# A change to a kernel

A Trainium2 kernel in raw Bass. Each change is traced through the code before it is run; then its result is given, and at the end why.

## The inputs

From the reference program:

~~~python
kernel_name = 'mk_adj_preln_d2_adj_r2_9b021c'
_drawn_inputs = setup_inputs
def setup_inputs(seed: int=0):
    np.random.seed(seed)
    _w = jnp.asarray
    def _rec_inputs():
        import jax
        import jax.numpy as jnp
        _gk = jax.random.key(seed)
        x = -0.0005207 + 1.001 * jax.random.normal(jax.random.fold_in(_gk, 1), (8192, 128), jnp.float32)
        _a = jax.random.bernoulli(jax.random.fold_in(_gk, 2), 0.00195312, (8192, 8192))
        _a = jnp.logical_or(_a, jnp.swapaxes(_a, -1, -2))
        _a = jnp.logical_or(_a, jnp.eye(8192, dtype=bool))
        adj = _a.astype(jnp.int32)
        return (x, adj)
    x, adj = _rec_inputs()
    def _L0_gnn_setup():
        import jax, jax.numpy as jnp
        import numpy as np
        N = 4096
        F_IN = 128
        F_OUT = 128
        ALPHA = 0.2
        NEG_BIG = -9000000000000000.0
        key = jax.random.key(seed)
        k1, k2, k3, k4 = jax.random.split(key, 4)
        h = jax.random.normal(k1, (N, F_IN), dtype=jnp.float32)
        adj = jax.random.randint(k2, (N, N), 0, 2, dtype=jnp.int32)
        W = jax.random.normal(k3, (F_IN, F_OUT), dtype=jnp.float32) * (1.414 / np.sqrt(F_IN))
        a = jax.random.normal(k4, (2 * F_OUT, 1), dtype=jnp.float32) * (1.414 / np.sqrt(2 * F_OUT))
        return {'h': h, 'adj': adj, 'W': W, 'a': a}
    _L0_gnn_all = _L0_gnn_setup()
    _L0_gnn_in = {k: v for k, v in _L0_gnn_all.items() if k in ('W', 'a')}
    del _L0_gnn_all
    def _L1_gnn_setup():
        import jax, jax.numpy as jnp
        import numpy as np
        N, D, H = (4096, 128, 128)
        KEEP_RATIO = 0.5
        TEMP = 1.0
        COS_EPS = 0.0001
        NEG = -9000000000000000.0
        def _cos_normalize(x):
            n = jnp.linalg.norm(x, axis=-1, keepdims=True)
            return x / jnp.maximum(n, COS_EPS)
        key = jax.random.key(seed)
        k1, k2, k3, k4 = jax.random.split(key, 4)
        features = jax.random.normal(k1, (N, D), dtype=jnp.float32)
        adj = jax.random.randint(k2, (N, N), 0, 2, dtype=jnp.int32)
        Wq = jax.random.normal(k3, (H, D), dtype=jnp.float32) * 0.001
        Wk = jax.random.normal(k4, (H, D), dtype=jnp.float32) * 0.001
        return {'features': features, 'adj': adj, 'Wq': Wq, 'Wk': Wk}
    _L1_gnn_all = _L1_gnn_setup()
    _L1_gnn_in = {k: v for k, v in _L1_gnn_all.items() if k in ('Wq', 'Wk')}
    del _L1_gnn_all
    return {'x': x, 'adj': adj, 'L0_gnn_W': _L0_gnn_in['W'], 'L0_gnn_a': _L0_gnn_in['a'], 'L1_gnn_Wq': _L1_gnn_in['Wq'], 'L1_gnn_Wk': _L1_gnn_in['Wk']}
def setup_inputs(seed=0):
    import zlib
    import numpy as np
    out = dict(_drawn_inputs(seed))
    spreads = {}
    factors = {}
    for name, (base, spread) in spreads.items():
        noise = np.random.default_rng([zlib.crc32(name.encode()), seed]).standard_normal(out[name].shape)
        drawn = base * np.exp(spread * noise) if base else spread * noise
        out[name] = jnp.asarray(drawn.astype(out[name].dtype))
    for name, factor in factors.items():
        out[name] = (out[name] * factor).astype(out[name].dtype)
    return out
~~~

## The kernel

This version passes the check below. Parts that the changes do not touch are left out, as marked.

~~~python
import numpy as np
import concourse.bass as bass
from concourse import mybir
from contextlib import ExitStack
F32, F16, I32 = mybir.dt.float32, mybir.dt.float16, mybir.dt.int32
ALU = mybir.AluOpType
ACT = mybir.ActivationFunctionType
AX = mybir.AxisListType
N, D, P = 8192, 128, 128
T = N // P
IW = 512
NI = N // IW
NJ = T // 2
STEP = 2048
RING = 4
RING0 = 8
LAG = 3
C0 = 1024
NC0 = N // C0
IT0 = C0 // P
U0 = T // (STEP // C0)
G0 = U0 // RING0
IT1 = IW // P
G1 = T // (STEP // IW) // RING
VW = D + 2
UW = 2 * D + 2
TG = T // 4
X_GROUPS = (0, 2, 4, 8, 12, TG)
LEAD = 7
EPS = 1e-5
ALPHA = 0.2
LIFT = 10.0
LIFT_V = 4.0
BELOW = 1.0 - 2.0 ** -11
EMPTY = 2.0 ** -110
COS_EPS = 1e-4
ZT = 4
UNIT = 64.0
TINY = 1e-30
LN = ("diff", "total", "m2", "dsq", "between", "var", "rstd", "nbias")
EPI0 = ("den", "neg", "elu", "x1", "stats") + LN + ("hi", "lo")
EPI1 = ("some", "max", "recip", "scale", "keep", "kept", "y")
def graph_layers(nc, x, adj, w, wt, a, wqk, out):
    ctx = ExitStack()
    with ctx:
        def sb(name, shape, dt=F32):
            return ctx.enter_context(nc.sbuf_tensor(name, shape, dt))
        def sem(name):
            return ctx.enter_context(nc.semaphore(name))
        a_rows = nc.dram_tensor("a_rows", [T, P], F32, kind="Internal").ap()
        x1_dram = nc.dram_tensor("x1_dram", [P, N], F32, kind="Internal").ap()
        h_dram = nc.dram_tensor("h_dram", [P, N], F32, kind="Internal").ap()
        ident = sb("ident", [P, P])
        a_sb = sb("a_sb", [P, 2])
        wqk_sb = sb("wqk_sb", [P, 2 * D])
        empty_w = sb("empty_w", [P, P])
        v_sum = sb("v_sum", [P, D + 1])
        stats2 = sb("stats2", [P, IT0, 6])
        small = sb("small", [P, 6, T])
        rstd = sb("rstd", [P, T])
# ... lines 61 to 70 left out
        norm = sb("norm", [P, 4, 8])
# ... lines 72 to 75 left out
        q_buf = sb("q_buf", [P, 2, N], F16)
        u_buf = sb("u_buf", [P, T, UW], F16)
# ... lines 78 to 83 left out
        k_buf = v_buf[:, 0:N].bitcast(F16).rearrange("p (s n) -> p s n", s=2)
        xs = q_buf[:, :, :].rearrange("p s n -> p (s n)").bitcast(F32)
        scratch = hl_buf[:, :, :, :].rearrange("p s r n -> p (s r n)").bitcast(F32)
        z_buf = scratch[:, 0:C0]
        e_buf = scratch[:, C0:2 * C0]
        h_buf = scratch[:, 2 * C0:3 * C0]
        vz_ring = scratch[:, 2 * C0:2 * C0 + 2 * ZT * (D + 1)].rearrange("p (r t c) -> p r t c", r=2, t=ZT)
        h_ring = scratch[:, 6 * IW:8 * IW].rearrange("p (r n) -> p r n", r=2)
        ht_ring = scratch[:, 8 * IW:10 * IW].rearrange("p (r n) -> p r n", r=2)
        sq_buf = scratch[:, 10 * IW:12 * IW]
        qk_ring = scratch[:, 12 * IW:16 * IW].rearrange("p (r n) -> p r n", r=2)
        w_ext = scratch[:, 0:VW]
        wt_sb = scratch[:, IW:IW + P]
        stats1 = scratch[:, 2 * IW:2 * IW + 6 * T].rearrange("p (t s) -> p t s", s=6)
        at_sb = scratch[0:T, 15 * IW:15 * IW + P]
        row_word = scratch[0:T, 14 * IW:14 * IW + P]
# ... lines 100 to 103 left out
        bank = ctx.enter_context(nc.psum_tensor("bank", [P, 8, 512], F32))
        s_w = sem("weights_in")
        s_x = [sem(f"x_in{i}") for i in range(len(X_GROUPS) - 1)]
        s_ident = sem("ident_ready")
# ... lines 108 to 135 left out
        s_free = sem("layer0_sums_read")
        s_pre = sem("sums_preset")
        s_ev = sem("epilogue0_vector")
        s_ea = sem("epilogue0_scalar")
        s_x1w = sem("x1_written")
        s_hw = sem("h_written")
        s_hm = [sem("h_in0"), sem("h_in1")]
        s_ht = sem("ht_ready")
        s_htc = sem("ht_copied")
        s_qk = sem("qk_ready")
        s_sq = sem("squares_ready")
        s_n2 = sem("norm_step")
        s_nr = sem("norm_root")
        s_qn = sem("qk_scaled")
        s_qt = sem("qkt_ready")
        s_hi = sem("qk_high")
        s_lo = sem("qk_low")
# ... lines 153 to 164 left out
        def acc0(par, it):
            b, k = 3 * par + it // 3, it % 3
            return bank[:, b, k * (D + 1):(k + 1) * (D + 1)]
        def acc0_group(par, b):
            n = min(3, IT0 - 3 * b)
            return bank[:, 3 * par + b, 0:n * (D + 1)].rearrange("p (n c) -> p n c", n=n)
        def ht_bank(r):
            return bank[:, 6 + r, :]
        def qk_banks(r):
            return bank[:, 2 * r:2 * r + 2, :].rearrange("p b n -> p (b n)")
        def qkt_bank(i):
            return bank[:, 4 + i, :]
        def acc1(par, it):
            return bank[:, 4 + 2 * par + it // 2, (it % 2) * (D + 1):(it % 2 + 1) * (D + 1)]
        def slot(k, dt=F32):
            return ring[:, k, :].bitcast(dt) if dt != F32 else ring[:, k, :]
        def words0(k):
            return slot(k).rearrange("p (b j n) -> p b j n", b=2, j=2)
        def weights0(k, part):
            return slot(k, F16).rearrange("p (b j n s) -> p b j n s", b=2, j=2, s=2)[:, :, :, :, 1 - part]
        def chunks0(chunk):
            for c in range(NC0):
                chunk(c, c % 2)
        def chunks1(chunk):
            for i in range(NI):
                chunk(i, i % 2)
        SN0 = NC0 * G0
        @block.sync
        def _(sp):
            def load_x(i):
                q = slice(X_GROUPS[i] * IW, X_GROUPS[i + 1] * IW)
                sp.dma_start(xs[:, q], x[:, q]).then_inc(s_x[i], 16)
            load_x(0)
            load_x(1)
            sp.dma_start(w_ext[:, 0:D], w).then_inc(s_w, 16)
            sp.dma_start(wt_sb[:, :], wt).then_inc(s_w, 16)
            sp.dma_start(a_sb[:, :], a).then_inc(s_w, 16)
            sp.dma_start(wqk_sb[:, :], wqk).then_inc(s_w, 16)
            for i in range(2, len(X_GROUPS) - 1):
                load_x(i)
            adj_lanes = adj.rearrange("b j p n -> p b j n")
            def load0(c, j, k):
                sp.dma_start(slot(k, I32).rearrange("p (b j n) -> p b j n", b=2, j=1),
                             adj_lanes[:, bass.ds(2 * c, 2), bass.ds(j, 1), :]).then_inc(s_adj[k], 16)
            def load1(i, j, k):
                sp.dma_start(adj_ring[:, k, :].rearrange("p (b j n) -> p b j n", b=1, j=2),
                             adj_lanes[:, bass.ds(i, 1), bass.ds(2 * j, 2), :]).then_inc(s_adj[k], 16)
            for k in range(RING0):
                load0(0, k, k)
            sp.wait_ge(s_word, 2)
            sp.dma_start(a_rows[:, :], row_word).then_inc(s_aw, 16)
            sp.wait_ge(s_aw, 16)
            a_flat = a_rows.rearrange("t p -> (t p)")
            def load_r(c, par):
                row = a_flat[bass.ds(c * C0, C0)].rearrange("(o n) -> o n", o=1)
                sp.dma_start(r_ring[:, par, :], row.to_broadcast([P, C0])).then_inc(s_rin[par], 16)
            load_r(0, 0)
            def load_h(g, r):
                sp.dma_start(h_ring[:, r, :], h_dram[:, bass.ds(g * IW, IW)]).then_inc(s_hm[r], 16)
            def chunk(c, par):
                first = isinstance(c, int) and c == 0
                last = isinstance(c, int) and c == NC0 - 1
                def group(g):
                    for k in range(RING0):
                        sp.wait_ge(s_used, U0 * c + RING0 * (g - 1) + k + 1)
                        load0(c, RING0 * g + k, k)
                if not first:
                    group(0)
                if not last:
                    if not first:
                        sp.wait_ge(s_p, U0 * c)
                    load_r(c + 1, 1 - par)
                with sp.Fori(0, G0 - 2) as h:
                    group(h + 1)
                if last:
                    sp.wait_ge(s_hw, 16 * (NC0 - 1))
                    load_h(0, 0)
                    load_h(1, 1)
                group(G0 - 1)
            chunks0(chunk)
            for k in range(RING):
                sp.wait_ge(s_used, NC0 * U0 - RING0 + k + 1)
                load1(0, k, k)
            with sp.Fori(0, NI // 2 - 2) as gg:
                for r in range(2):
                    sp.wait_ge(s_ht, 2 * gg + r + 1)
                    load_h(2 * gg + r + 2, r)
            sp.wait_ge(s_hw, 16 * NC0)
            for r in range(2):
                sp.wait_ge(s_ht, NI - 3 + r)
                load_h(NI - 2 + r, r)
            def chunk1(i, par):
                first = isinstance(i, int) and i == 0
                def group(g):
                    for k in range(RING):
                        sp.wait_ge(s_m, RING * (G1 * i + g - 1) + k + 1)
                        load1(i, RING * g + k, k)
                if not first:
                    group(0)
                with sp.Fori(0, G1 - 1) as h:
                    group(h + 1)
            chunks1(chunk1)
        @block.gpsimd
        def _(pool):
            nc.gpsimd.memset(ident[:, :], 0.0).then_inc(s_ident, 1)
            pool.wait_ge(s_ident, 1)
            nc.gpsimd.affine_select(out=ident[:, :], in_=ident[:, :], compare_op=ALU.not_equal, fill=1.0,
                                    base=0, pattern=[[-1, P]], channel_multiplier=1).then_inc(s_ident, 1)
            nc.gpsimd.memset(empty_w[:, :], EMPTY).then_inc(s_const, 1)
            nc.gpsimd.memset(u_buf[:, :, D:D + 2], 1.0).then_inc(s_const, 1)
            pool.wait_ge(s_ab, 5)
            nc.gpsimd.partition_all_reduce(ab_top[:, :], ab_max[:, :], P, bass.bass_isa.ReduceOp.max).then_inc(s_top, 1)
        @block.scalar
        def _(act):
            act.wait_ge(s_wa, 1)
            nc.scalar.activation(w_ext[:, D:VW], bank[:, 7, 0:2], ACT.Copy).then_inc(s_wa_sb, 1)
            def copy_h1t(g, start=False):
                act.wait_ge(s_h1t, g + 1)
                if not start:
                    act.wait_ge(s_wh, g - 1)
                nc.scalar.activation(ht_ring[:, g % 2, :], bank[:, g % 2, :], ACT.Relu,
                                     accum_out=h_sums[:, g:g + 1]).then_inc(s_h1c, 1)
            def evac1(g):
                act.wait_ge(s_wh, g + 1)
                for b in range(2):
                    src = bank[:, 2 + 2 * (g % 2) + b, 0:2 * VW].rearrange("p (n c) -> p n c", n=2)
                    ins = nc.scalar.activation(v0[:, 4 * g + 2 * b:4 * g + 2 * b + 2, :], src, ACT.Copy)
                ins.then_inc(s_whc, 1)
            def root1(q):
                act.wait_ge(s_stat, len(LN) * q + LN.index("var") + 1)
                nc.scalar.activation(small[:, 4, 16 * q:16 * q + 16], small[:, 3, 16 * q:16 * q + 16],
                                     ACT.Sqrt).then_inc(s_sd, 1)
# ... lines 297 to 299 left out
            for g in range(TG):
# ... lines 301 to 305 left out
                if g == TG - 4:
                    act.wait_ge(s_ident, 2)
                    nc.scalar.activation(warm[:, :], ident[:, 0:1], ACT.Exp)
            act.wait_ge(s_vsum, 1)
            nc.scalar.activation(v_sum[:, 0:D], bank[:, 6, 0:D], ACT.Copy).then_inc(s_vsum, 1)
            act.wait_ge(s_at, 1)
            act.wait_ge(s_ab, 13)
# ... lines 313 to 316 left out
            def value_high(q):
                act.wait_ge(s_vz, q + 1)
                nc.scalar.activation(v2_tiles[:, ZT * q:ZT * q + ZT, 0:D + 1], vz_ring[:, q % 2, :, :],
                                     ACT.Copy).then_inc(s_vh, 1)
            def preset(par):
                for i in range(3):
                    g = acc0_group(par, i)
                    ins = nc.scalar.activation(g, v_sum[:, :].unsqueeze(1).to_broadcast([P, g.shape[1], D + 1]),
                                               ACT.Copy, scale=EMPTY)
                ins.then_inc(s_pre, 1)
            def epilogue(c, par):
                at = lambda step: len(EPI0) * c + EPI0.index(step) + 1
                def quotient():
                    act.wait_ge(s_ev, at("den"))
                    for it in range(IT0):
                        ins = nc.scalar.activation(z_buf[:, it * P:(it + 1) * P], acc0(par, it)[:, 0:D], ACT.Copy,
                                                   scale=den[:, 0, it:it + 1])
                    ins.then_inc(s_free, 1)
                    if not (isinstance(c, int) and c == NC0 - 1):
                        act.wait_ge(s_free, c + 1)
                        act.nop(nofuse=True)
                        preset(par)
                def exponential():
                    act.wait_ge(s_ev, at("neg"))
                    nc.scalar.activation(e_buf, e_buf, ACT.Exp).then_inc(s_ea, 1)
                def root():
                    act.wait_ge(s_ev, at("x1"))
                    act.dma_start(x1_dram[:, bass.ds(c * C0, C0)], xs[:, bass.ds(c * C0, C0)]).then_inc(s_x1w, 16)
                    act.wait_ge(s_ev, at("var"))
                    nc.scalar.activation(small[:, 4, 0:IT0], small[:, 3, 0:IT0], ACT.Sqrt).then_inc(s_ea, 1)
                def normalised(lo=0, hi=IT0):
                    if lo == 0:
                        act.wait_ge(s_ev, at("nbias"))
                        if not (isinstance(c, int) and c == 0):
                            act.wait_ge(s_hw, 16 * c)
                    act.nop(nofuse=True)
                    for it in range(lo, hi):
                        ins = nc.scalar.activation(h_buf[:, it * P:(it + 1) * P], xs[:, bass.ds(c * C0 + it * P, P)],
                                                   ACT.Relu, bias=nbias[:, it:it + 1], scale=rstd[:, it:it + 1])
                    if hi < IT0:
                        return
                    ins.then_inc(s_ea, 1)
                    act.wait_ge(s_ea, 3 * c + 3)
                    act.dma_start(h_dram[:, bass.ds(c * C0, C0)], h_buf).then_inc(s_hw, 16)
                return quotient, exponential, root, normalised
            def chunk(c, par):
                first = isinstance(c, int) and c == 0
                if first:
                    parts = {2 * q - 3: (lambda q=q: value_high(q)) for q in range(2, T // ZT)}
                    value_high(0)
                    value_high(1)
                    act.wait_ge(s_vsum, 2)
                    preset(1)
                else:
                    parts = dict(zip((5, 9, 13, 17), epilogue(c - 1, 1 - par)))
                for u in range(U0):
                    k = u % RING0
                    act.wait_ge(s_adj[k], 16 * (G0 * c + u // RING0 + 1))
                    act.nop(nofuse=True)
                    nc.scalar.activation(slot(k), slot(k, I32), ACT.Sign).then_inc(s_sg, 1)
                    if u in parts:
                        parts[u]()
            def copy_ht(g, r):
                act.wait_ge(s_ht, g + 1)
                nc.scalar.activation(ht_ring[:, r, :], ht_bank(r), ACT.Copy).then_inc(s_htc, 1)
            chunks0(chunk)
            copy_ht(0, 0)
            copy_ht(1, 1)
            nc.scalar.activation(warm[:, :], ident[:, 0:1], ACT.Exp)
            quotient, exponential, ln_root, normalised = epilogue(NC0 - 1, 1)
            quotient()
            act.wait_ge(s_x1w, 16 * (NC0 - 1))
            def square(g, r):
                act.wait_ge(s_qk, g + 1)
                nc.scalar.activation(sq_buf, qk_banks(r), ACT.Square).then_inc(s_sq, 1)
            def high(g):
                act.wait_ge(s_qt, g + 1)
                act.nop(nofuse=True)
                nc.scalar.activation(q_buf[:, 0, bass.ds(g * IW, IW)], qkt_bank(0), ACT.Copy).then_inc(s_hi, 1)
                nc.scalar.activation(k_buf[:, 0, bass.ds(g * IW, IW)], qkt_bank(1), ACT.Copy).then_inc(s_hi, 1)
            def root(g):
                act.wait_ge(s_n2, 3 * g + 1)
                nc.scalar.activation(norm[:, 1, :], norm[:, 0, :], ACT.Sqrt).then_inc(s_nr, 1)
            def block_of(g, r, head=False):
                root(g)
                square(g + 1, 1 - r)
                copy_ht(g + 2, r)
                if not head:
                    high(g - 1)
# ... lines 406 to 414 left out
            block_of(7, 1)
            act.wait_ge(s_x1w, 16 * NC0)
            with act.Fori(0, NI // 2 - 5) as gg:
                for r in range(2):
# ... lines 419 to 423 left out
            def exps(n, k, halves=(0, 1)):
                for hf in halves:
                    act.wait_ge(s_s, 2 * n + hf + 1)
                    nc.scalar.activation(p_ring[:, k, hf * 1024:(hf + 1) * 1024],
                                         bank[:, 2 * hf:2 * hf + 2, :].rearrange("p b n -> p (b n)"), ACT.Exp,
                                         scale=1.0 / (UNIT * UNIT)).then_inc(s_e, 1)
            def high_part(n, k):
                act.wait_ge(s_m, n + 1)
                nc.scalar.activation(hl_buf[:, 0, k, :], p_ring[:, k, :], ACT.Copy).then_inc(s_ph, 1)
            def epilogue1(i, par):
                at = lambda step: len(EPI1) * i + EPI1.index(step) + 1
                def quotient():
                    act.wait_ge(s_fv, at("scale"))
                    for it in range(IT1):
                        ins = nc.scalar.activation(e_t[:, it * P:(it + 1) * P], acc1(par, it)[:, 0:D], ACT.Copy,
                                                   scale=den[:, 3, it:it + 1])
                    ins.then_inc(s_ofree, 1)
                def store():
                    act.wait_ge(s_fv, at("y"))
                    act.dma_start(out[:, bass.ds(i * IW, IW)], e_y).then_inc(s_out, 16)
                return quotient, store
            def residual(i):
                act.dma_start(e_x1, x1_dram[:, bass.ds(i * IW, IW)]).then_inc(s_fin, 16)
                act.dma_start(e_h, h_dram[:, bass.ds(i * IW, IW)]).then_inc(s_fin, 16)
            def chunk1(i, par):
                first = isinstance(i, int) and i == 0
                parts = {}
                if not first:
                    quotient, store = epilogue1(i - 1, 1 - par)
                    parts = {(1, 1): quotient, (2, 1): store, (2, 2): lambda: residual(i)}
                for g in range(G1):
                    for k in range(RING):
                        n = RING * (G1 * i + g) + k
                        if not (first and g == k == 0):
                            exps(n, k)
                        if not (first and g == k == 0):
                            high_part(n - 1, (k - 1) % RING)
                        if isinstance(g, int) and (g, k) in parts:
                            parts[g, k]()
            exps(0, 0, (0,))
            high(NI - 2)
            exps(0, 0, (1,))
            high(NI - 1)
            residual(0)
            chunks1(chunk1)
            high_part(NI * RING * G1 - 1, RING - 1)
# ... lines 470 to 473 left out
        def _(dve):
            V = nc.vector
            def variance(stats, lo, hi, at, done):
                me, mo = stats[:, lo:hi, 1], stats[:, lo:hi, 4]
                qe, qo = stats[:, lo:hi, 2], stats[:, lo:hi, 5]
                diff, total, sq, var = (small[:, i, lo:hi] for i in range(4))
                V.tensor_tensor(diff, me, mo, ALU.subtract).then_inc(done, 1)
                V.tensor_tensor(total, me, mo, ALU.add).then_inc(done, 1)
                V.tensor_tensor(sq, qe, qo, ALU.add).then_inc(done, 1)
                dve.wait_ge(done, at("m2"))
                V.tensor_tensor(var, diff, diff, ALU.mult).then_inc(done, 1)
                dve.wait_ge(done, at("dsq"))
                V.tensor_scalar(var, var, 0.25, EPS, ALU.mult, ALU.add).then_inc(done, 1)
                dve.wait_ge(done, at("between"))
                V.scalar_tensor_tensor(var, sq, 1.0 / D, var, ALU.mult, ALU.add).then_inc(done, 1)
            def scale_bias(lo, hi, at, done):
                V.reciprocal(rstd[:, lo:hi], small[:, 4, lo:hi]).then_inc(done, 1)
                dve.wait_ge(done, at("rstd"))
                V.scalar_tensor_tensor(nbias[:, lo:hi], small[:, 1, lo:hi], -0.5, rstd[:, lo:hi],
                                       ALU.mult, ALU.mult).then_inc(done, 1)
            def norm1(g):
                if g >= 2:
                    dve.wait_ge(s_h1t, g - 1)
                for k in range(4):
                    t = 4 * g + k
                    ins = V.tensor_scalar(h_ring[:, g % 2, k * P:(k + 1) * P], xs[:, t * P:(t + 1) * P],
                                          rstd[:, t:t + 1], nbias[:, t:t + 1], ALU.mult, ALU.add)
                ins.then_inc(s_h1, 1)
            ln_at = lambda q: (lambda step: len(LN) * q + LN.index(step) + 1)
            def statistics(g):
                if g >= TG:
                    return
                if g in X_GROUPS:
                    dve.wait_ge(s_x[X_GROUPS.index(g)], 16)
                for t in range(4 * g, 4 * g + 4):
                    ins = V.bn_stats(stats1[:, t, :], xs[:, t * P:(t + 1) * P])
                ins.then_inc(s_stats, 1)
            def quarter_variance(q):
                dve.wait_ge(s_stats, 4 * (q + 1))
                variance(stats1, 16 * q, 16 * q + 16, ln_at(q), s_stat)
            def quarter_scales(q):
                dve.wait_ge(s_sd, q + 1)
                scale_bias(16 * q, 16 * q + 16, ln_at(q), s_stat)
# ... lines 517 to 560 left out
            def split_words(word, x, done, first):
                halves = word.bitcast(F16).rearrange("p (n s) -> p n s", s=2)
                V.tensor_scalar(halves[:, :, 1], x, BELOW, None, ALU.mult).then_inc(done, 1)
                dve.wait_ge(done, first)
                V.tensor_tensor(halves[:, :, 0], x, halves[:, :, 1], ALU.subtract).then_inc(done, 1)
# ... lines 566 to 571 left out
            def value_scaled(q):
                if q >= 2:
                    dve.wait_ge(s_vl, q - 1)
                f4 = f_col[:, ZT * q:ZT * q + ZT].unsqueeze(2).to_broadcast([P, ZT, D + 1])
                V.tensor_tensor(vz_ring[:, q % 2, :, :], v0[:, ZT * q:ZT * q + ZT, 0:D + 1], f4,
                                ALU.mult).then_inc(s_vz, 1)
            def value_low(q):
                dve.wait_ge(s_vh, q + 1)
                tiles = v2_tiles[:, ZT * q:ZT * q + ZT, :]
                V.tensor_tensor(tiles[:, :, VW:VW + D + 1], vz_ring[:, q % 2, :, :], tiles[:, :, 0:D + 1],
                                ALU.subtract).then_inc(s_vl, 1)
            def epilogue(c, par):
                at = lambda step: len(EPI0) * c + EPI0.index(step) + 1
                def denominators():
                    dve.wait_ge(s_used, U0 * (c + 1))
                    for b in range(3):
                        g = acc0_group(par, b)
                        ins = V.reciprocal(den[:, 0, 3 * b:3 * b + g.shape[1]], g[:, :, D])
                    ins.then_inc(s_ev, 1)
                def negative():
                    dve.wait_ge(s_free, c + 1)
                    V.tensor_scalar(e_buf, z_buf, 0.0, None, ALU.min).then_inc(s_ev, 1)
                def residual():
                    dve.wait_ge(s_ea, 3 * c + 1)
                    V.scalar_tensor_tensor(z_buf, z_buf, 0.0, e_buf, ALU.max, ALU.add).then_inc(s_ev, 1)
                    dve.wait_ge(s_ev, at("elu"))
                    x1 = xs[:, bass.ds(c * C0, C0)]
                    V.scalar_tensor_tensor(x1, z_buf, -1.0, x1, ALU.add, ALU.add).then_inc(s_ev, 1)
                def moments():
                    dve.wait_ge(s_ev, at("x1"))
                    dve.nop(nofuse=True)
                    for it in range(IT0):
                        ins = V.bn_stats(stats2[:, it, :], xs[:, bass.ds(c * C0 + it * P, P)])
                    ins.then_inc(s_ev, 1)
                    dve.wait_ge(s_ev, at("stats"))
                    variance(stats2, 0, IT0, at, s_ev)
                def scales():
                    dve.wait_ge(s_ea, 3 * c + 2)
                    scale_bias(0, IT0, at, s_ev)
                def split():
                    dve.wait_ge(s_ea, 3 * c + 3)
                    h8 = h_buf.rearrange("p (t f) -> p t f", f=D)
                    hi = u_buf[:, bass.ds(c * IT0, IT0), 0:D]
                    V.tensor_copy(hi, h8).then_inc(s_ev, 1)
                    dve.wait_ge(s_ev, at("hi"))
                    V.tensor_tensor(u_buf[:, bass.ds(c * IT0, IT0), D + 2:UW], h8, hi, ALU.subtract).then_inc(s_ev, 1)
                return denominators, negative, residual, moments, scales, split
            def chunk(c, par):
                first = isinstance(c, int) and c == 0
                if first:
                    parts = {2 * q - 4: (lambda q=q: value_scaled(q)) for q in range(2, T // ZT)}
                    parts |= {2 * q - 3: (lambda q=q: value_low(q)) for q in range(2, T // ZT)}
                    value_scaled(0)
                    value_scaled(1)
                    value_low(0)
                    value_low(1)
                else:
                    parts = dict(zip((3, 7, 10, 11, 15, 19), epilogue(c - 1, 1 - par)))
                dve.wait_ge(s_rin[par], 8 * c + 16 - 8 * par)
                dve.nop(nofuse=True)
                for u in range(U0):
                    k = u % RING0
                    n = U0 * c + u
                    dve.wait_ge(s_sg, n + 1)
                    dve.nop(nofuse=True)
                    for jj in range(2):
                        half = words0(k)[:, :, jj, :]
                        ins = V.scalar_tensor_tensor(half, r_ring[:, par, :].rearrange("p (b n) -> p b n", b=2),
                                                     th_word[:, 2 * u + jj:2 * u + jj + 1], half, ALU.max, ALU.mult)
                    ins.then_inc(s_p, 1)
                    if u in parts:
                        parts[u]()
            chunks0(chunk)
            denominators, negative, residual, moments, scales, split = epilogue(NC0 - 1, 1)
            denominators()
            negative()
            def norms(g):
                dve.wait_ge(s_sq, g + 1)
                V.reduce_sum(norm[:, 0, :], sq_buf.rearrange("p (v f) -> p v f", f=D), AX.X).then_inc(s_n2, 1)
            def scaled(g, r, start=False):
                dve.wait_ge(s_nr, g + 1)
                if not start:
                    dve.wait_ge(s_qt, g - 1)
                V.tensor_scalar(norm[:, 2, :], norm[:, 1, :], COS_EPS, 1.0 / UNIT, ALU.max, ALU.mult).then_inc(s_n2, 1)
                dve.wait_ge(s_n2, 3 * g + 2)
                V.reciprocal(norm[:, 3, :], norm[:, 2, :]).then_inc(s_n2, 1)
                dve.wait_ge(s_n2, 3 * g + 3)
                src = qk_banks(r).rearrange("p (v f) -> p v f", f=D)
                V.tensor_tensor(qk_ring[:, r, :].rearrange("p (v f) -> p v f", f=D), src,
                                norm[:, 3, :].unsqueeze(2).to_broadcast([P, 8, D]), ALU.mult).then_inc(s_qn, 1)
            def low(g):
                for i, buf in enumerate((q_buf, k_buf)):
                    dve.wait_ge(s_hi, 2 * g + i + 1)
                    at = bass.ds(g * IW, IW)
                    V.tensor_tensor(buf[:, 1, at], qkt_bank(i), buf[:, 0, at], ALU.subtract).then_inc(s_lo, 1)
            def block_of(g, r, head=False):
                norms(g)
                if not head:
                    low(g - 2)
                scaled(g, r, start=head)
            block_of(0, 0, head=True)
            residual()
            block_of(1, 1, head=True)
            moments()
            block_of(2, 0)
            scales()
            for g in range(3, 8):
                block_of(g, g % 2)
            split()
            with dve.Fori(0, NI // 2 - 4) as gg:
                for r in range(2):
                    block_of(2 * gg + r + 8, r)
            low(NI - 2)
            def mask(n, k, turn):
                dve.wait_ge(s_e, 2 * n + 2)
                dve.wait_ge(s_adj[k], 16 * (SN0 + turn + 1))
                V.scalar_tensor_tensor(p_ring[:, k, :], adj_ring[:, k, :], 0.0, p_ring[:, k, :],
                                       ALU.is_gt, ALU.mult).then_inc(s_m, 1)
            def low_part(n, k):
                dve.wait_ge(s_ph, n + 1)
                V.tensor_tensor(hl_buf[:, 1, k, :], p_ring[:, k, :], hl_buf[:, 0, k, :],
                                ALU.subtract).then_inc(s_pl, 1)
            def epilogue1(i, par):
                at = lambda step: len(EPI1) * i + EPI1.index(step) + 1
# ... lines 696 to 698 left out
                def factors():
                    dve.wait_ge(s_pv, RING * G1 * (i + 1))
                    V.tensor_scalar(c22(1), s, 0.0, 0.5, ALU.is_gt, ALU.mult).then_inc(s_fv, 1)
                    V.tensor_scalar(c22(0), s, TINY, None, ALU.max).then_inc(s_fv, 1)
                    dve.wait_ge(s_fv, at("max"))
                    V.reciprocal(c4(2), c4(0)).then_inc(s_fv, 1)
                    dve.wait_ge(s_fv, at("recip"))
                    V.tensor_tensor(c4(3), c4(2), c4(1), ALU.mult).then_inc(s_fv, 1)
                    V.tensor_scalar(c4(0), c4(1), -1.0, 1.0, ALU.mult, ALU.add).then_inc(s_fv, 1)
                def kept():
                    dve.wait_ge(s_fv, at("keep"))
                    dve.wait_ge(s_fin, 32 * (i + 1))
                    if not (isinstance(i, int) and i == 0):
# ... lines 712 to 717 left out
                def total():
                    dve.wait_ge(s_fv, at("kept"))
                    dve.wait_ge(s_ofree, i + 1)
                    V.tensor_tensor(e_y, e_y, e_t, ALU.add).then_inc(s_fv, 1)
                return factors, kept, total
            def chunk1(i, par):
                first = isinstance(i, int) and i == 0
                parts = {}
                if not first:
                    factors, kept, total = epilogue1(i - 1, 1 - par)
                    parts = {(0, 3): factors, (1, 1): kept, (1, 3): total}
                for g in range(G1):
                    for k in range(RING):
                        turn = G1 * i + g
                        n = RING * turn + k
                        mask(n, k, turn)
                        if first and g == k == 0:
                            low(NI - 1)
                        else:
                            low_part(n - 1, (k - 1) % RING)
                        if isinstance(g, int) and (g, k) in parts:
                            parts[g, k]()
# ... lines 740 to 744 left out
        def _(pe):
            mm = nc.tensor.matmul
            pe.wait_ge(s_w, 64)
            mm(bank[:, 7, 0:2], wt_sb[:, :], a_sb[:, :], start=True, stop=True).then_inc(s_wa, 1)
            pe.wait_ge(s_ident, 2)
            def transpose(dst, src, done):
                for k in range(4):
                    f = slice(k * P, (k + 1) * P)
                    ins = nc.tensor.transpose(dst[:, f], src[:, f], ident[:, :])
                ins.then_inc(done, 1)
            def t1(g, r, start=False):
                pe.wait_ge(s_h1, g + 1)
                if not start:
                    pe.wait_ge(s_h1c, g - 1)
                transpose(bank[:, r, :], h_ring[:, r, :], s_h1t)
# ... lines 760 to 781 left out
            mm(bank[:, 6, 0:D], h_sums[:, TG:TG + 1].to_broadcast([P, P]), w_ext[:, 0:D],
               start=True, stop=True).then_inc(s_vsum, 1)
            pe.wait_ge(s_ab, 8)
            nc.tensor.transpose(bank[0:T, 7, 0:P], ab_col[:, 0, :], ident[:, :]).then_inc(s_at, 1)
            pe.wait_ge(s_whc, T // 4)
            pe.wait_ge(s_const, 2)
            parts = ((0, 0), (0, 1), (1, 0))
            def t2(g, r, start=False):
                pe.wait_ge(s_hm[r], 8 * (g - r) + 16)
                if not start:
                    pe.wait_ge(s_htc, g - 1)
                transpose(ht_bank(r), h_ring[:, r, :], s_ht)
            def chunk(c, par):
                first = isinstance(c, int) and c == 0
                def group(g, peeled=False):
                    for k in range(RING0):
                        u = RING0 * g + k
                        if peeled and k == 0 and not first:
                            pe.wait_ge(s_pre, c)
                        if first:
                            pe.wait_ge(s_vl, 4 * g + k // 2 + 1)
                        pe.wait_ge(s_p, U0 * c + u + 1)
                        for jj in range(2):
                            j = 2 * u + jj
                            for it in range(IT0):
                                f = slice((it % 4) * P, (it % 4 + 1) * P)
                                for ps, us in parts:
                                    ins = mm(acc0(par, it), weights0(k, ps)[:, it // 4, jj, f],
                                             v2[:, bass.ds((2 * j + us) * VW, D + 1)],
                                             start=False, stop=False, skip_group_check=True)
                        ins.then_inc(s_used, 1)
                if first:
                    pe.wait_ge(s_vsum, 2)
                    for it in range(IT0):
                        mm(acc0(par, it), empty_w[:, :], v_sum[:, :], start=it % 3 == 0, stop=False, skip_group_check=True)
                group(0, peeled=True)
                with pe.Fori(0, G0 - 2) as h:
                    group(h + 1)
                if isinstance(c, int) and c == NC0 - 1:
                    t2(0, 0, True)
                    t2(1, 1, True)
                group(G0 - 1)
            chunks0(chunk)
            def qk(g, r, start=False):
                pe.wait_ge(s_htc, g + 1)
                if not start:
                    pe.wait_ge(s_qn, g - 1)
                for k in range(4):
                    ins = mm(qk_banks(r)[:, k * 2 * D:(k + 1) * 2 * D],
                             ht_ring[:, r, k * P:(k + 1) * P], wqk_sb[:, :], start=True, stop=True)
                ins.then_inc(s_qk, 1)
            def t3(g, r, start=False):
                pe.wait_ge(s_qn, g + 1)
                if not start:
                    pe.wait_ge(s_lo, 2 * g)
                for k in range(4):
                    for i in range(2):
                        v = (2 * k + i) * D
                        ins = nc.tensor.transpose(qkt_bank(i)[:, k * P:(k + 1) * P], qk_ring[:, r, v:v + D], ident[:, :])
                ins.then_inc(s_qt, 1)
            qk(0, 0, True)
            t2(2, 0)
            pe.wait_ge(s_free, NC0)
            qk(1, 1, True)
            qk(2, 0)
            t2(3, 1)
            t3(0, 0, True)
            with pe.Fori(0, NI // 2 - 2) as gg:
                for r in range(2):
                    g = 2 * gg + r + 2
                    qk(g + 1, 1 - r)
                    t2(g + 2, r)
                    t3(g - 1, 1 - r)
            qk(NI - 1, 1)
            t3(NI - 3, 1)
            def scores(i, g, k, start, halves=(0, 1)):
                n = RING * (G1 * i + g) + k
                for hf in halves:
                    if not start:
                        pe.wait_ge(s_e, 2 * (n - 1) + hf + 1)
                    for m in range(2):
                        j = 4 * (RING * g + k) + 2 * hf + m
                        for x, (qs, ks) in enumerate(parts):
                            ins = mm(bank[:, 2 * hf + m, :], q_buf[:, qs, bass.ds(j * P, P)],
                                     k_buf[:, ks, bass.ds(i * IW, IW)], start=(x == 0), stop=(x == 2))
                    ins.then_inc(s_s, 1)
            def values(i, q, k, par, head=False, tail=False):
                n = RING * G1 * i + q
                pe.wait_ge(s_pl, n + 1)
# ... lines 871 to 881 left out
            def chunk1(i, par):
                first = isinstance(i, int) and i == 0
                for k in range(RING):
                    if first and k == 3:
                        pe.wait_ge(s_lo, 2 * NI)
                    if not (first and k == 0):
                        scores(i, 0, k, False)
                    if k >= LAG:
                        values(i, k - LAG, k - LAG, par, head=(k == LAG))
                    elif not first:
                        values(i - 1, RING * G1 - LAG + k, RING - LAG + k, 1 - par, tail=(k == LAG - 1))
                with pe.Fori(0, G1 - 1) as h:
                    for k in range(RING):
                        scores(i, h + 1, k, False)
                        values(i, RING * h + k + RING - LAG, (k - LAG) % RING, par)
            pe.wait_ge(s_lo, 2)
            pe.wait_ge(s_qn, NI - 1)
            scores(0, 0, 0, True, (0,))
# ... lines 900 to 906 left out
def kernel(x, adj, L0_gnn_W, L0_gnn_a, L1_gnn_Wq, L1_gnn_Wk):
    import concourse.bacc as bacc
    from concourse.bass_utils import run_bass_kernel_spmd
    def lanes(m):
        return np.ascontiguousarray(np.asarray(m).reshape(T, P, D).transpose(1, 0, 2).reshape(P, N))
# ... lines 912 to 921 left out
    args = [nc.dram_tensor(n, v.shape, mybir.dt.from_np(v.dtype), kind="ExternalInput").ap() for n, v in arrays.items()]
    args.append(nc.dram_tensor("out", (P, N), F32, kind="ExternalOutput").ap())
# ... lines 924 to 928 left out
~~~

## The check

Each version is built for the chip and then run in the instruction-level simulator with its race detector on. The run must end, and the outputs must be finite and agree with the reference within bounds. A version can fail by a data race, a semaphore race, a deadlock, NaN or inf, wrong values, a read of memory that it has not written, or a refusal by the build. The simulator fills memory that was never written with NaN and refuses most reads of bytes that still belong to an earlier tile.

## Change 1, to the kernel above

~~~diff
--- before.py
+++ after.py
@@ -37,6 +37,7 @@
 ZT = 4
 UNIT = 64.0
 TINY = 1e-30
+W_TOP = 4096.0
 LN = ("diff", "total", "m2", "dsq", "between", "var", "rstd", "nbias")
 EPI0 = ("den", "neg", "elu", "x1", "stats") + LN + ("hi", "lo")
 EPI1 = ("some", "max", "recip", "scale", "keep", "kept", "y")
@@ -51,6 +52,8 @@
         x1_dram = nc.dram_tensor("x1_dram", [P, N], F32, kind="Internal").ap()
         h_dram = nc.dram_tensor("h_dram", [P, N], F32, kind="Internal").ap()
         ident = sb("ident", [P, P])
+        ident16 = sb("ident16", [P, P], F16)
+        w_scale = sb("w_scale", [P, 4])
         a_sb = sb("a_sb", [P, 2])
         wqk_sb = sb("wqk_sb", [P, 2 * D])
         empty_w = sb("empty_w", [P, P])
@@ -88,8 +91,13 @@
         e_buf = scratch[:, C0:2 * C0]
         h_buf = scratch[:, 2 * C0:3 * C0]
         vz_ring = scratch[:, 2 * C0:2 * C0 + 2 * ZT * (D + 1)].rearrange("p (r t c) -> p r t c", r=2, t=ZT)
+        wqk16 = wqk_sb[:, :].bitcast(F16).rearrange("p (s n) -> p s n", s=2)
+        wqk_tmp = scratch[:, 12 * IW:12 * IW + 2 * D]
+        wqk_tmp16 = wqk_tmp.bitcast(F16).rearrange("p (s n) -> p s n", s=2)
         h_ring = scratch[:, 6 * IW:8 * IW].rearrange("p (r n) -> p r n", r=2)
         ht_ring = scratch[:, 8 * IW:10 * IW].rearrange("p (r n) -> p r n", r=2)
+        ht16_ring = ht_ring.bitcast(F16)
+        sq_half = h_ring[:, 0, :].rearrange("p (v f) -> p v f", f=D // 2)
         sq_buf = scratch[:, 10 * IW:12 * IW]
         qk_ring = scratch[:, 12 * IW:16 * IW].rearrange("p (r n) -> p r n", r=2)
         w_ext = scratch[:, 0:VW]
@@ -139,7 +147,10 @@
         s_ea = sem("epilogue0_scalar")
         s_x1w = sem("x1_written")
         s_hw = sem("h_written")
-        s_hm = [sem("h_in0"), sem("h_in1")]
+        s_wsum = sem("wqk_sizes_summed")
+        s_wtop = sem("wqk_top_ready")
+        s_wk = sem("wqk_step")
+        s_nsum = sem("norm_squares_summed")
         s_ht = sem("ht_ready")
         s_htc = sem("ht_copied")
         s_qk = sem("qk_ready")
@@ -170,6 +181,8 @@
             return bank[:, 3 * par + b, 0:n * (D + 1)].rearrange("p (n c) -> p n c", n=n)
         def ht_bank(r):
             return bank[:, 6 + r, :]
+        def ht16_bank(r):
+            return ht_bank(r).bitcast(F16)
         def qk_banks(r):
             return bank[:, 2 * r:2 * r + 2, :].rearrange("p b n -> p (b n)")
         def qkt_bank(i):
@@ -219,8 +232,6 @@
                 row = a_flat[bass.ds(c * C0, C0)].rearrange("(o n) -> o n", o=1)
                 sp.dma_start(r_ring[:, par, :], row.to_broadcast([P, C0])).then_inc(s_rin[par], 16)
             load_r(0, 0)
-            def load_h(g, r):
-                sp.dma_start(h_ring[:, r, :], h_dram[:, bass.ds(g * IW, IW)]).then_inc(s_hm[r], 16)
             def chunk(c, par):
                 first = isinstance(c, int) and c == 0
                 last = isinstance(c, int) and c == NC0 - 1
@@ -236,23 +247,11 @@
                     load_r(c + 1, 1 - par)
                 with sp.Fori(0, G0 - 2) as h:
                     group(h + 1)
-                if last:
-                    sp.wait_ge(s_hw, 16 * (NC0 - 1))
-                    load_h(0, 0)
-                    load_h(1, 1)
                 group(G0 - 1)
             chunks0(chunk)
             for k in range(RING):
                 sp.wait_ge(s_used, NC0 * U0 - RING0 + k + 1)
                 load1(0, k, k)
-            with sp.Fori(0, NI // 2 - 2) as gg:
-                for r in range(2):
-                    sp.wait_ge(s_ht, 2 * gg + r + 1)
-                    load_h(2 * gg + r + 2, r)
-            sp.wait_ge(s_hw, 16 * NC0)
-            for r in range(2):
-                sp.wait_ge(s_ht, NI - 3 + r)
-                load_h(NI - 2 + r, r)
             def chunk1(i, par):
                 first = isinstance(i, int) and i == 0
                 def group(g):
@@ -272,12 +271,25 @@
                                     base=0, pattern=[[-1, P]], channel_multiplier=1).then_inc(s_ident, 1)
             nc.gpsimd.memset(empty_w[:, :], EMPTY).then_inc(s_const, 1)
             nc.gpsimd.memset(u_buf[:, :, D:D + 2], 1.0).then_inc(s_const, 1)
+            pool.wait_ge(s_ident, 2)
+            nc.gpsimd.tensor_copy(ident16[:, :], ident[:, :]).then_inc(s_ident, 1)
+            pool.wait_ge(s_wsum, 1)
+            nc.gpsimd.partition_all_reduce(w_scale[:, 1:2], w_scale[:, 0:1], P,
+                                           bass.bass_isa.ReduceOp.max).then_inc(s_wtop, 1)
             pool.wait_ge(s_ab, 5)
             nc.gpsimd.partition_all_reduce(ab_top[:, :], ab_max[:, :], P, bass.bass_isa.ReduceOp.max).then_inc(s_top, 1)
+            for g in range(NI):
+                pool.wait_ge(s_sq, g + 1)
+                if g:
+                    pool.wait_ge(s_n2, 3 * g - 2)
+                nc.gpsimd.tensor_tensor(sq_half, sq_buf.rearrange("p (v f) -> p v f", f=D)[:, :, 0:D // 2],
+                                        sq_buf.rearrange("p (v f) -> p v f", f=D)[:, :, D // 2:D], ALU.add).then_inc(s_nsum, 1)
         @block.scalar
         def _(act):
             act.wait_ge(s_wa, 1)
             nc.scalar.activation(w_ext[:, D:VW], bank[:, 7, 0:2], ACT.Copy).then_inc(s_wa_sb, 1)
+            act.wait_ge(s_w, 64)
+            nc.scalar.activation(wqk_tmp, wqk_sb[:, :], ACT.Abs, accum_out=w_scale[:, 0:1]).then_inc(s_wsum, 1)
             def copy_h1t(g, start=False):
                 act.wait_ge(s_h1t, g + 1)
                 if not start:
@@ -378,7 +390,7 @@
                         parts[u]()
             def copy_ht(g, r):
                 act.wait_ge(s_ht, g + 1)
-                nc.scalar.activation(ht_ring[:, r, :], ht_bank(r), ACT.Copy).then_inc(s_htc, 1)
+                nc.scalar.activation(ht16_ring[:, r, :], ht16_bank(r), ACT.Copy).then_inc(s_htc, 1)
             chunks0(chunk)
             copy_ht(0, 0)
             copy_ht(1, 1)
@@ -460,6 +472,7 @@
                             high_part(n - 1, (k - 1) % RING)
                         if isinstance(g, int) and (g, k) in parts:
                             parts[g, k]()
+            act.wait_ge(s_hw, 16 * NC0)
             exps(0, 0, (0,))
             high(NI - 2)
             exps(0, 0, (1,))
@@ -616,6 +629,19 @@
                     dve.wait_ge(s_ev, at("hi"))
                     V.tensor_tensor(u_buf[:, bass.ds(c * IT0, IT0), D + 2:UW], h8, hi, ALU.subtract).then_inc(s_ev, 1)
                 return denominators, negative, residual, moments, scales, split
+            def split_wqk():
+                dve.wait_ge(s_wtop, 1)
+                V.tensor_scalar(w_scale[:, 1:2], w_scale[:, 1:2], TINY, 1.0 / W_TOP, ALU.max, ALU.mult).then_inc(s_wk, 1)
+                dve.wait_ge(s_wk, 1)
+                V.reciprocal(w_scale[:, 2:3], w_scale[:, 1:2]).then_inc(s_wk, 1)
+                dve.wait_ge(s_wk, 2)
+                V.tensor_scalar(w_scale[:, 3:4], w_scale[:, 2:3], COS_EPS, None, ALU.mult).then_inc(s_wk, 1)
+                V.tensor_scalar(wqk_tmp16[:, 0, :], wqk_sb[:, :], w_scale[:, 2:3], None, ALU.mult).then_inc(s_wk, 1)
+                dve.wait_ge(s_wk, 4)
+                V.scalar_tensor_tensor(wqk_tmp16[:, 1, :], wqk_sb[:, :], w_scale[:, 2:3], wqk_tmp16[:, 0, :],
+                                       ALU.mult, ALU.subtract).then_inc(s_wk, 1)
+                dve.wait_ge(s_wk, 5)
+                V.tensor_copy(wqk_sb[:, :], wqk_tmp).then_inc(s_wk, 1)
             def chunk(c, par):
                 first = isinstance(c, int) and c == 0
                 if first:
@@ -627,6 +653,8 @@
                     value_low(1)
                 else:
                     parts = dict(zip((3, 7, 10, 11, 15, 19), epilogue(c - 1, 1 - par)))
+                if c == 1:
+                    parts[24] = split_wqk
                 dve.wait_ge(s_rin[par], 8 * c + 16 - 8 * par)
                 dve.nop(nofuse=True)
                 for u in range(U0):
@@ -646,13 +674,13 @@
             denominators()
             negative()
             def norms(g):
-                dve.wait_ge(s_sq, g + 1)
-                V.reduce_sum(norm[:, 0, :], sq_buf.rearrange("p (v f) -> p v f", f=D), AX.X).then_inc(s_n2, 1)
+                dve.wait_ge(s_nsum, g + 1)
+                V.reduce_sum(norm[:, 0, :], sq_half, AX.X).then_inc(s_n2, 1)
             def scaled(g, r, start=False):
                 dve.wait_ge(s_nr, g + 1)
                 if not start:
                     dve.wait_ge(s_qt, g - 1)
-                V.tensor_scalar(norm[:, 2, :], norm[:, 1, :], COS_EPS, 1.0 / UNIT, ALU.max, ALU.mult).then_inc(s_n2, 1)
+                V.tensor_scalar(norm[:, 2, :], norm[:, 1, :], w_scale[:, 3:4], 1.0 / UNIT, ALU.max, ALU.mult).then_inc(s_n2, 1)
                 dve.wait_ge(s_n2, 3 * g + 2)
                 V.reciprocal(norm[:, 3, :], norm[:, 2, :]).then_inc(s_n2, 1)
                 dve.wait_ge(s_n2, 3 * g + 3)
@@ -785,12 +813,17 @@
             nc.tensor.transpose(bank[0:T, 7, 0:P], ab_col[:, 0, :], ident[:, :]).then_inc(s_at, 1)
             pe.wait_ge(s_whc, T // 4)
             pe.wait_ge(s_const, 2)
+            pe.wait_ge(s_ident, 3)
             parts = ((0, 0), (0, 1), (1, 0))
             def t2(g, r, start=False):
-                pe.wait_ge(s_hm[r], 8 * (g - r) + 16)
+                pe.wait_ge(s_ev, len(EPI0) * (g // 2) + EPI0.index("lo") + 1)
                 if not start:
                     pe.wait_ge(s_htc, g - 1)
-                transpose(ht_bank(r), h_ring[:, r, :], s_ht)
+                for part in range(2):
+                    for k in range(4):
+                        ins = nc.tensor.transpose(ht16_bank(r)[:, part * IW + k * P:part * IW + (k + 1) * P],
+                                                  u_buf[:, 4 * g + k, part * (D + 2):part * (D + 2) + D], ident16[:, :])
+                ins.then_inc(s_ht, 1)
             def chunk(c, par):
                 first = isinstance(c, int) and c == 0
                 def group(g, peeled=False):
@@ -827,8 +860,10 @@
                 if not start:
                     pe.wait_ge(s_qn, g - 1)
                 for k in range(4):
-                    ins = mm(qk_banks(r)[:, k * 2 * D:(k + 1) * 2 * D],
-                             ht_ring[:, r, k * P:(k + 1) * P], wqk_sb[:, :], start=True, stop=True)
+                    for x, (hs, ws) in enumerate(parts):
+                        ins = mm(qk_banks(r)[:, k * 2 * D:(k + 1) * 2 * D],
+                                 ht16_ring[:, r, hs * IW + k * P:hs * IW + (k + 1) * P], wqk16[:, ws, :],
+                                 start=(x == 0), stop=(x == 2))
                 ins.then_inc(s_qk, 1)
             def t3(g, r, start=False):
                 pe.wait_ge(s_qn, g + 1)
@@ -839,6 +874,7 @@
                         v = (2 * k + i) * D
                         ins = nc.tensor.transpose(qkt_bank(i)[:, k * P:(k + 1) * P], qk_ring[:, r, v:v + D], ident[:, :])
                 ins.then_inc(s_qt, 1)
+            pe.wait_ge(s_wk, 6)
             qk(0, 0, True)
             t2(2, 0)
             pe.wait_ge(s_free, NC0)
@@ -846,12 +882,10 @@
             qk(2, 0)
             t2(3, 1)
             t3(0, 0, True)
-            with pe.Fori(0, NI // 2 - 2) as gg:
-                for r in range(2):
-                    g = 2 * gg + r + 2
-                    qk(g + 1, 1 - r)
-                    t2(g + 2, r)
-                    t3(g - 1, 1 - r)
+            for g in range(2, NI - 2):
+                qk(g + 1, (g + 1) % 2)
+                t2(g + 2, g % 2)
+                t3(g - 1, (g - 1) % 2)
             qk(NI - 1, 1)
             t3(NI - 3, 1)
             def scores(i, g, k, start, halves=(0, 1)):
~~~

### Trace

1. Hunks in order.
- Constant `W_TOP`; SBUF tensors `ident16` (256 B per partition) and `w_scale` (16 B).
- Views: `wqk16` over `wqk_sb`; `wqk_tmp`/`wqk_tmp16` at scratch words 6144..6400; `ht16_ring` over `ht_ring`; `sq_half` over `h_ring` slot 0, words 3072..3584.
- `s_hm` goes; `s_wsum`, `s_wtop`, `s_wk`, `s_nsum` come. `ht16_bank` is the F16 view of banks 6 and 7.
- Sync loses `load_h` and its waits.
- Pool gains the `ident16` cast, a maximum over `w_scale`, and 16 half-sums into `sq_half`.
- Scalar gains an Abs with a sum, an F16 `copy_ht`, and `act.wait_ge(s_hw, 16 * NC0)`.
- Vector gains `split_wqk` in chunk 1 at u=24; `norms` reads `sq_half`; `scaled` takes its floor from `w_scale[:, 3:4]`.
- PE: `t2` reads `u_buf`, `qk` makes three F16 products, waits on `s_ident` and `s_wk` are added, and the Fori is unrolled.

2. Is `u_buf` written before `t2` reads it? `t2(g)` waits for `len(EPI0) * (g // 2) + EPI0.index("lo") + 1`. EPI0 has 5+8+2=15 names, with "lo" at 14. The printed increments per epilogue are den, neg, elu, x1, stats, six in `variance`, two in `scale_bias`, hi and lo: 15. Chunk c holds tiles 8c..8c+7, which are groups 2c and 2c+1. So g=0,1 wait for 15; g=7 for 60; g=14,15 for 120. The last is the `lo` write of the final `split()`. Columns: hi at 0:128 and lo at `D + 2:UW` = 130:258; `t2` reads 0:128 and 130:258, so the ones columns are skipped.

3. Can that wait close a cycle? `t2(0)` and `t2(1)` sit before group 3 of chunk 7, and split(0) ran in chunk 1 at u=19. `t2(12)` needs 105, from chunk 7's u=19. `t2(14)` is issued at g=12, after qk(13) and t3(10). Vector's `split()` follows block_of(7), which needs qk(7) and t3(5), both much earlier on PE. It also needs `s_ea` at 24, from the last `normalised`. Its calls on Scalar are left out, but the Scalar code before `block_of(7, 1)` ends needs `s_ht` only up to copy_ht(9). No cycle through t2(14) appears.

4. F16 transpose legality and layout. The input is F16, the identity is F16 and the output is the F16 view of a 512-word bank, 1024 wide. Part 0 takes 0..511 and part 1 takes 512..1023. The Trainium skill's PSUM page says a 2-byte transpose writes pairs of slots as words, with each element right where runs are even, unit-stepped and word-aligned. Each output is 128 slots starting at a multiple of 128. It also clears the bank's bits, but banks 6 and 7 hold no open accumulation here, since acc0 uses banks 0..5. ScalarE may read any dtype from PSUM. `copy_ht` moves 1024 F16 values to a 1024-wide slot. `ident16` is cast by Pool after `s_ident` reaches 2, and `pe.wait_ge(s_ident, 3)` precedes chunk 0.

5. The reuse of banks 6/7 and of `ht_ring`. `t2(g)` still waits for `s_htc` at g-1, so copy g-2 has read the bank. copy_ht(g+2) follows square(g+1), which waits for `s_qk` at g+2; qk(g) has then read its slot. Both hold.

6. `qk`: stationary `hs*IW + k*P`, 128 wide, matches the transposes. `wqk16[:, ws, :]` is 256 wide, and the output is 256 words, two k per bank. The three products of one k run consecutively, with start at x=0. When k=1 starts in the same bank it clears bits, but k=0's group has ended and its data stays. k=0, 1, 2, 3 fill 0..1023 as before.

7. Who writes the F16 weights? Abs writes `wqk_tmp` and sums into `w_scale[:, 0:1]` after `s_w` 64, the full four DMAs. Pool waits for `s_wsum`, Vector for `s_wtop`. In `split_wqk` step 2 reads step 1 after `s_wk` 1, steps 3 and 4 read the reciprocal after 2, the low part waits for 4, and the copy for 5. The copy overwrites `wqk_sb` after both readers finished. Six increments meet `pe.wait_ge(s_wk, 6)` before qk(0). The last act of PE before that is chunk 7, while the split is in chunk 1: no deadlock.

8. Does the fp32 copy of F16 pairs corrupt them? A NaN word needs an upper half of infinity or NaN; the row sum is scaled to at most 4096, so no half reaches that. A tiny upper half makes a subnormal word; even if such words were lost, only some low parts would go, each near 2^-11 of its weight. Harmless.

9. Does scaling change the answer? `w_scale[:, 2]` is W_TOP over the largest row sum s; q and k become multiples by that factor. The norm grows equally, and the floor is COS_EPS times the same factor, so the quotient is unchanged. Weights near 0.001 with row sums near 0.2 become about 20, with lows near 0.005: F16 holds both. The missing low-low term is around 2^-22. Precision is kept.

10. `wqk_tmp` storage. Words 6144..6400 lie outside z, e and h buffers (0..3071), rings 3072..5119, `row_word` at 7168 and `at_sb` at 7680. Lines 100 to 103 are left out and could hold other scratch views; nothing is guessed. `qk_ring` takes the words only after layer 0.

11. Pool half-sums: `sq_half` is 8×64 = 512 words, exactly slot 0; inputs are SBUF F32, so Pool may read them. Trip 0 waits for `s_sq` 1. Trip 1 waits for `s_sq` 2 and `s_n2` 1, the reduce of 0. Trip 15 waits for `s_n2` 43 = 3*14+1, the reduce of 14. Could square(g+1) overwrite `sq_buf` while Pool reads? `root(g)` first waits for `s_n2` at 3g+1, and that reduce waited for `s_nsum` g+1, so Pool's read is complete. No cycle: Pool g needs only square g and reduce g-1.

12. Other users of words 3072..3583. The `t1` transposes ended in the prelude; `vz_ring` reaches 3080 but is finished in chunk 0; `t2` has left `h_ring`. In layer 1 `high_part(3, 3)` writes there, gated by `s_m`, which Vector raises after reduce 15. Ordered.

13. The removed loads carried `sp.wait_ge(s_hw, 16 * NC0)`. Two kinds of user need it: `residual(14)` and `residual(15)`, which read the last chunk's part of `h_dram`, and `high_part(2, 2)` overwriting `h_buf` at 2048..3071. Both follow the new Scalar wait in program order. Earlier chunks still wait for `s_hw` at 16c before rewriting `h_buf`.

14. The unrolled PE loop: g=2 gives qk(3,1), t2(4,0), t3(1,1); g=13 gives qk(14,0), t2(15,1), t3(12,0). These equal the Fori's trips. `load1` does not depend on the removed loads. SBUF growth is 272 bytes.

15. Weighing: no fault found in the printed lines. The riskiest new access is PE reading `u_buf` for g=14 and 15, closed by the wait for `s_ev` 120 in `t2`; next is `sq_half` reuse, closed by `pool.wait_ge(s_n2, 3 * g - 2)`. The remaining doubt is the hidden scratch views and the builder's handling of a three-dimensional bitcast. The forecast is a pass.

Verdict before the run: it passes the check (chance of passing: 86 in 100).

### Result

The version passed the check. It also gave the right result on a Trainium2 chip.

## Why change 1 passed

A near version was refused by the build:

~~~text
ValueError: I-2404 (InstTensorCopy): ins[0], tensor 'bank', is in PSUM, which the Pool engine (nc.gpsimd) cannot read or write, and the compiler refuses it. Issue this instruction on nc.vector or nc.scalar, or give it a tensor in SBUF
  line 948, in kernel: graph_layers(nc, *args)
  line 264, in graph_layers: @block.gpsimd
  line 282, in _: nc.gpsimd.tensor_copy(k_buf[:, 0, at], qkt_bank(1)).then_inc(s_hik, 1)
~~~

From that version to this one (the hunks that bear on the fault; 5 others are left out):

~~~diff
--- before.py
+++ after.py
@@ -97,4 +98,5 @@
         ht_ring = scratch[:, 8 * IW:10 * IW].rearrange("p (r n) -> p r n", r=2)
         ht16_ring = ht_ring.bitcast(F16)
+        sq_half = h_ring[:, 0, :].rearrange("p (v f) -> p v f", f=D // 2)
         sq_buf = scratch[:, 10 * IW:12 * IW]
         qk_ring = scratch[:, 12 * IW:16 * IW].rearrange("p (r n) -> p r n", r=2)
@@ -278,11 +280,9 @@
             nc.gpsimd.partition_all_reduce(ab_top[:, :], ab_max[:, :], P, bass.bass_isa.ReduceOp.max).then_inc(s_top, 1)
             for g in range(NI):
-                at = slice(g * IW, (g + 1) * IW)
-                pool.wait_ge(s_qt, g + 1)
-                nc.gpsimd.tensor_copy(k_buf[:, 0, at], qkt_bank(1)).then_inc(s_hik, 1)
-                pool.wait_ge(s_hik, g + 1)
-                nc.gpsimd.tensor_tensor(k_buf[:, 1, at], qkt_bank(1), k_buf[:, 0, at], ALU.subtract).then_inc(s_lo, 1)
-                pool.wait_ge(s_hi, g + 1)
-                nc.gpsimd.tensor_tensor(q_buf[:, 1, at], qkt_bank(0), q_buf[:, 0, at], ALU.subtract).then_inc(s_lo, 1)
+                pool.wait_ge(s_sq, g + 1)
+                if g:
+                    pool.wait_ge(s_n2, 3 * g - 2)
+                nc.gpsimd.tensor_tensor(sq_half, sq_buf.rearrange("p (v f) -> p v f", f=D)[:, :, 0:D // 2],
+                                        sq_buf.rearrange("p (v f) -> p v f", f=D)[:, :, D // 2:D], ALU.add).then_inc(s_nsum, 1)
         @block.scalar
         def _(act):
@@ -406,4 +406,5 @@
                 act.nop(nofuse=True)
                 nc.scalar.activation(q_buf[:, 0, bass.ds(g * IW, IW)], qkt_bank(0), ACT.Copy).then_inc(s_hi, 1)
+                nc.scalar.activation(k_buf[:, 0, bass.ds(g * IW, IW)], qkt_bank(1), ACT.Copy).then_inc(s_hi, 1)
             def root(g):
                 act.wait_ge(s_n2, 3 * g + 1)
@@ -673,6 +675,6 @@
             negative()
             def norms(g):
-                dve.wait_ge(s_sq, g + 1)
-                V.reduce_sum(norm[:, 0, :], sq_buf.rearrange("p (v f) -> p v f", f=D), AX.X).then_inc(s_n2, 1)
+                dve.wait_ge(s_nsum, g + 1)
+                V.reduce_sum(norm[:, 0, :], sq_half, AX.X).then_inc(s_n2, 1)
             def scaled(g, r, start=False):
                 dve.wait_ge(s_nr, g + 1)
@@ -686,6 +688,13 @@
                 V.tensor_tensor(qk_ring[:, r, :].rearrange("p (v f) -> p v f", f=D), src,
                                 norm[:, 3, :].unsqueeze(2).to_broadcast([P, 8, D]), ALU.mult).then_inc(s_qn, 1)
+            def low(g):
+                for i, buf in enumerate((q_buf, k_buf)):
+                    dve.wait_ge(s_hi, 2 * g + i + 1)
+                    at = bass.ds(g * IW, IW)
+                    V.tensor_tensor(buf[:, 1, at], qkt_bank(i), buf[:, 0, at], ALU.subtract).then_inc(s_lo, 1)
             def block_of(g, r, head=False):
                 norms(g)
+                if not head:
+                    low(g - 2)
                 scaled(g, r, start=head)
             block_of(0, 0, head=True)
@@ -701,4 +710,5 @@
                 for r in range(2):
                     block_of(2 * gg + r + 8, r)
+            low(NI - 2)
             def mask(n, k, turn):
                 dve.wait_ge(s_e, 2 * n + 2)
~~~

The near version broke at the work handed to Pool. The message refuses `nc.gpsimd.tensor_copy(k_buf[:, 0, at], qkt_bank(1))` because its input tensor 'bank' is in PSUM; the Trainium skill's PSUM page states the same rule. In the near version the two subtractions behind it also read `qkt_bank`. The message names only the copy.

This version takes those reads off Pool. Scalar's `high` copies both `qkt_bank(0)` and `qkt_bank(1)`, raising `s_hi` twice, and Vector's `low(g)` subtracts after `dve.wait_ge(s_hi, 2 * g + i + 1)`. Pool instead adds two halves of `sq_buf` into `sq_half`; both are SBUF views of `scratch`.

The new Pool work needs ordering, and the printed waits give it. `pool.wait_ge(s_sq, g + 1)` orders the square before the read, `pool.wait_ge(s_n2, 3 * g - 2)` orders the previous reduce before `sq_half` is rewritten, and `dve.wait_ge(s_nsum, g + 1)` orders the sum before its reader. `root(g)` waits for the reduce of `g` before Scalar's `square(g + 1)` overwrites `sq_buf`.

The new transposes read `u_buf` only after `s_ev` reaches the `lo` count, 15 per chunk.

The trace in hindsight. The forecast was right. Step 11 decided it on the point the near version shows: "inputs are SBUF F32, so Pool may read them", with counts 1 and 43 that recount correctly.

Step 8 is false in "only some low parts would go". `wqk16[:, 0, :]` packs neighbouring high parts two to a word, so losing a word with a tiny upper half could also lose a full-size high part. Whether the copy loses such words is not isolated by any run; the right results show no harm for this input.

Steps 3 and 10 met left-out lines: where the last `normalised` is called, and lines 100 to 103. The pass settles that no deadlock or harmful overlap arises there, and that the three-dimensional bitcast builds.

To carry over. When work moves to Pool, check that each operand lies in SBUF, since Pool cannot read PSUM; then check the waits on both sides of the buffer it newly writes.
